# Pool gather loop of the edge convolutions: a fill of a scratch tile between successive row gathers

A Trainium2 kernel in raw Bass, reviewed for correctness before it was run.

## The reference

~~~python
import numpy as np
import jax
import jax.numpy as jnp
def _softmax(x, axis=-1):
    return jax.nn.softmax(x, axis=axis)
def _gelu(x):
    return jax.nn.gelu(x, approximate=True)
def _silu(x):
    return jax.nn.silu(x)
def _sigmoid(x):
    return jax.nn.sigmoid(x)
def _layernorm(x, axis=-1, eps=1e-05):
    m = jnp.mean(x, axis=axis, keepdims=True)
    v = jnp.var(x, axis=axis, keepdims=True)
    return (x - m) / jnp.sqrt(v + eps)
def _scatter_add(tgt, idx, src, axis=0):
    return tgt.at[idx].add(src)
def _segment_sum(src, seg, n):
    return jax.ops.segment_sum(src, seg, n)
kernel_name = 'mk_gnn_resnorm_d4_gnn_r16_5ee241'
def setup_inputs(seed: int=0):
    np.random.seed(seed)
    _w = jnp.asarray
    def _rec_inputs():
        import jax
        import jax.numpy as jnp
        _gk = jax.random.key(seed)
        x = -0.0004402 + 1 * jax.random.normal(jax.random.fold_in(_gk, 1), (6250, 16), jnp.float32)
        src = jax.random.randint(jax.random.fold_in(_gk, 2), (200000,), 0, 6250, jnp.int32)
        dst = jnp.minimum((6250 * jax.random.uniform(jax.random.fold_in(_gk, 3), (200000,)) ** 2.0).astype(jnp.int32), 99999)
        _o = jnp.argsort(dst, stable=True)
        src = src[_o]
        dst = dst[_o]
        edge_attr_16 = -3.57403e-05 + 0.999761 * jax.random.normal(jax.random.fold_in(_gk, 12), (200000, 16), jnp.float32)
        edge_attr_8 = -5.3897e-05 + 0.999841 * jax.random.normal(jax.random.fold_in(_gk, 13), (200000, 8), jnp.float32)
        edge_type_8 = jax.random.randint(jax.random.fold_in(_gk, 15), (200000,), 0, 8, jnp.int32)
        node_vec1 = -0.00472126 + 0.997171 * jax.random.normal(jax.random.fold_in(_gk, 16), (6250, 1), jnp.float32)
        return (x, src, dst, edge_attr_16, edge_attr_8, edge_type_8, node_vec1)
    x, src, dst, edge_attr_16, edge_attr_8, edge_type_8, node_vec1 = _rec_inputs()
    def _L0_gnn_setup():
        import jax, jax.numpy as jnp
        import numpy as np
        N_NODES = 1875
        N_EDGES = 18750
        IN_FEATS = 16
        OUT_FEATS = 16
        EDGE_DIM = 16
        key = jax.random.key(seed)
        ks = jax.random.split(key, 8)
        feat = jax.random.normal(ks[0], (N_NODES, IN_FEATS), dtype=jnp.float32)
        efeat = jax.random.normal(ks[1], (N_EDGES, EDGE_DIM), dtype=jnp.float32)
        W_msg = jax.random.normal(ks[2], (EDGE_DIM, IN_FEATS * OUT_FEATS), dtype=jnp.float32) * 0.1
        b_msg = jnp.zeros((IN_FEATS * OUT_FEATS,), dtype=jnp.float32)
        W_attn = jax.random.normal(ks[3], (EDGE_DIM, IN_FEATS * OUT_FEATS), dtype=jnp.float32) * 0.1
        b_attn = jnp.zeros((IN_FEATS * OUT_FEATS,), dtype=jnp.float32)
        src = jax.random.randint(ks[4], (N_EDGES,), 0, N_NODES, dtype=jnp.int32)
        dst = jax.random.randint(ks[5], (N_EDGES,), 0, N_NODES, dtype=jnp.int32)
        return {'feat': feat, 'efeat': efeat, 'W_msg': W_msg, 'b_msg': b_msg, 'W_attn': W_attn, 'b_attn': b_attn, 'src': src, 'dst': dst}
    _L0_gnn_all = _L0_gnn_setup()
    _L0_gnn_in = {k: v for k, v in _L0_gnn_all.items() if k in ('W_msg', 'b_msg', 'W_attn', 'b_attn')}
    del _L0_gnn_all
    def _L1_gnn_setup():
        import jax, jax.numpy as jnp
        import numpy as np
        NUM_ENTITIES = 6250
        NUM_RELATIONS = 8
        NUM_CLASSES = 16
        HIDDEN = 16
        NUM_EDGES = 200000
        def rgcn_conv(x, src, dst, edge_type, W, root, bias):
            num_nodes = x.shape[0]
            x_src = x[src]
            msg = jnp.zeros((src.shape[0], W.shape[2]), x.dtype)
            for r in range(NUM_RELATIONS):
                msg = msg + jnp.where((edge_type == r)[:, None], x_src @ W[r], jnp.zeros((), x.dtype))
            cnt = jnp.zeros((num_nodes, NUM_RELATIONS), x.dtype).at[dst, edge_type].add(1.0)
            norm = 1.0 / jnp.maximum(cnt[dst, edge_type], 1.0)
            agg = jax.ops.segment_sum(msg * norm[:, None], dst, num_segments=num_nodes)
            return agg + x @ root + bias
        key = jax.random.key(seed)
        ks = jax.random.split(key, 9)
        s = 1.0 / np.sqrt(HIDDEN)
        edge_index = jax.random.randint(ks[0], (2, NUM_EDGES), 0, NUM_ENTITIES, dtype=jnp.int32)
        edge_type = jax.random.randint(ks[1], (NUM_EDGES,), 0, NUM_RELATIONS, dtype=jnp.int32)
        return {'embed': jax.random.normal(ks[2], (NUM_ENTITIES, HIDDEN), jnp.float32), 'W1': jax.random.normal(ks[3], (NUM_RELATIONS, HIDDEN, HIDDEN), jnp.float32) * s, 'root1': jax.random.normal(ks[4], (HIDDEN, HIDDEN), jnp.float32) * s, 'b1': jnp.zeros((HIDDEN,), jnp.float32), 'W2': jax.random.normal(ks[5], (NUM_RELATIONS, HIDDEN, NUM_CLASSES), jnp.float32) * s, 'root2': jax.random.normal(ks[6], (HIDDEN, NUM_CLASSES), jnp.float32) * s, 'b2': jnp.zeros((NUM_CLASSES,), jnp.float32), 'edge_index': edge_index, 'edge_type': edge_type}
    _L1_gnn_all = _L1_gnn_setup()
    _L1_gnn_in = {k: v for k, v in _L1_gnn_all.items() if k in ('W1', 'root1', 'b1', 'W2', 'root2', 'b2')}
    del _L1_gnn_all
    def _L2_gnn_setup():
        import jax, jax.numpy as jnp
        import numpy as np
        N_NODES = 6250
        N_EDGES = 200000
        D_NODE = 16
        D_EDGE = 8
        D_HIDDEN = 16
        key = jax.random.key(seed)
        ks = jax.random.split(key, 8)
        node_features = jax.random.normal(ks[0], (N_NODES, D_NODE), dtype=jnp.float32)
        edge_attr_e3nn = jax.random.normal(ks[1], (N_EDGES, D_EDGE), dtype=jnp.float32)
        node_attr_scalar_raw = jax.random.normal(ks[2], (N_NODES, 1), dtype=jnp.float32)
        W_msg_tp = jax.random.normal(ks[3], (D_NODE, D_EDGE, D_HIDDEN), dtype=jnp.float32)
        W_msg_lin = jax.random.normal(ks[4], (D_HIDDEN, D_HIDDEN), dtype=jnp.float32)
        W_upd_tp = jax.random.normal(ks[5], (D_NODE, D_HIDDEN, D_HIDDEN), dtype=jnp.float32)
        W_upd_lin = jax.random.normal(ks[6], (D_HIDDEN, D_NODE), dtype=jnp.float32)
        edge_index = jax.random.randint(ks[7], (2, N_EDGES), 0, N_NODES, dtype=jnp.int64)
        return {'node_features': node_features, 'edge_attr_e3nn': edge_attr_e3nn, 'node_attr_scalar_raw': node_attr_scalar_raw, 'W_msg_tp': W_msg_tp, 'W_msg_lin': W_msg_lin, 'W_upd_tp': W_upd_tp, 'W_upd_lin': W_upd_lin, 'edge_index': edge_index}
    _L2_gnn_all = _L2_gnn_setup()
    _L2_gnn_in = {k: v for k, v in _L2_gnn_all.items() if k in ('W_msg_tp', 'W_msg_lin', 'W_upd_tp', 'W_upd_lin')}
    del _L2_gnn_all
    def _L3_gnn_setup():
        import jax, jax.numpy as jnp
        import numpy as np
        N_NODES = 3125
        N_EDGES = 25000
        D = 16
        E_FEAT = 8
        N_LAYERS = 3
        BN_EPS = 1e-05
        def _nnconv(x, src, dst, edge_attr, ew, eb, rw, rb):
            W = (edge_attr @ ew + eb).reshape(edge_attr.shape[0], x.shape[1], rw.shape[1])
            xj = x[src]
            msg = jnp.einsum('ei,eio->eo', xj, W)
            agg = jax.ops.segment_sum(msg, dst, num_segments=x.shape[0])
            return agg + x @ rw + rb
        def _batchnorm(x, gamma, beta):
            mean = jnp.mean(x, axis=0)
            var = jnp.mean(jnp.square(x - mean), axis=0)
            return (x - mean) * jax.lax.rsqrt(var + BN_EPS) * gamma + beta
        key = jax.random.key(seed)
        ks = jax.random.split(key, 12)
        x = jax.random.normal(ks[0], (N_NODES, D), dtype=jnp.float32)
        edge_index = jax.random.randint(ks[1], (2, N_EDGES), 0, N_NODES, dtype=jnp.int64)
        edge_attr = jax.random.normal(ks[2], (N_EDGES, E_FEAT), dtype=jnp.float32)
        s = 0.1
        edge_w = jax.random.normal(ks[3], (N_LAYERS, E_FEAT, D * D), dtype=jnp.float32) * s
        edge_b = jax.random.normal(ks[4], (N_LAYERS, D * D), dtype=jnp.float32) * s
        root_w = jax.random.normal(ks[5], (N_LAYERS, D, D), dtype=jnp.float32) * s
        root_b = jax.random.normal(ks[6], (N_LAYERS, D), dtype=jnp.float32) * s
        bn_gamma = jnp.ones((N_LAYERS - 1, D), dtype=jnp.float32)
        bn_beta = jnp.zeros((N_LAYERS - 1, D), dtype=jnp.float32)
        pred_w = jax.random.normal(ks[7], (D, D), dtype=jnp.float32) * s
        pred_b = jax.random.normal(ks[8], (D,), dtype=jnp.float32) * s
        return {'x': x, 'edge_index': edge_index, 'edge_attr': edge_attr, 'edge_w': edge_w, 'edge_b': edge_b, 'root_w': root_w, 'root_b': root_b, 'bn_gamma': bn_gamma, 'bn_beta': bn_beta, 'pred_w': pred_w, 'pred_b': pred_b}
    _L3_gnn_all = _L3_gnn_setup()
    _L3_gnn_in = {k: v for k, v in _L3_gnn_all.items() if k in ('edge_w', 'edge_b', 'root_w', 'root_b', 'bn_gamma', 'bn_beta', 'pred_w', 'pred_b')}
    del _L3_gnn_all
    return {'x': x, 'src': src, 'dst': dst, 'edge_attr_16': edge_attr_16, 'edge_attr_8': edge_attr_8, 'edge_type_8': edge_type_8, 'node_vec1': node_vec1, 'L0_gnn_W_msg': _L0_gnn_in['W_msg'], 'L0_gnn_b_msg': _L0_gnn_in['b_msg'], 'L0_gnn_W_attn': _L0_gnn_in['W_attn'], 'L0_gnn_b_attn': _L0_gnn_in['b_attn'], 'L1_gnn_W1': _L1_gnn_in['W1'], 'L1_gnn_root1': _L1_gnn_in['root1'], 'L1_gnn_b1': _L1_gnn_in['b1'], 'L1_gnn_W2': _L1_gnn_in['W2'], 'L1_gnn_root2': _L1_gnn_in['root2'], 'L1_gnn_b2': _L1_gnn_in['b2'], 'L2_gnn_W_msg_tp': _L2_gnn_in['W_msg_tp'], 'L2_gnn_W_msg_lin': _L2_gnn_in['W_msg_lin'], 'L2_gnn_W_upd_tp': _L2_gnn_in['W_upd_tp'], 'L2_gnn_W_upd_lin': _L2_gnn_in['W_upd_lin'], 'L3_gnn_edge_w': _L3_gnn_in['edge_w'], 'L3_gnn_edge_b': _L3_gnn_in['edge_b'], 'L3_gnn_root_w': _L3_gnn_in['root_w'], 'L3_gnn_root_b': _L3_gnn_in['root_b'], 'L3_gnn_bn_gamma': _L3_gnn_in['bn_gamma'], 'L3_gnn_bn_beta': _L3_gnn_in['bn_beta'], 'L3_gnn_pred_w': _L3_gnn_in['pred_w'], 'L3_gnn_pred_b': _L3_gnn_in['pred_b']}
def reference(x, src, dst, edge_attr_16, edge_attr_8, edge_type_8, node_vec1, L0_gnn_W_msg, L0_gnn_b_msg, L0_gnn_W_attn, L0_gnn_b_attn, L1_gnn_W1, L1_gnn_root1, L1_gnn_b1, L1_gnn_W2, L1_gnn_root2, L1_gnn_b2, L2_gnn_W_msg_tp, L2_gnn_W_msg_lin, L2_gnn_W_upd_tp, L2_gnn_W_upd_lin, L3_gnn_edge_w, L3_gnn_edge_b, L3_gnn_root_w, L3_gnn_root_b, L3_gnn_bn_gamma, L3_gnn_bn_beta, L3_gnn_pred_w, L3_gnn_pred_b):
    import jax
    import jax.numpy as jnp
    def _L0_gnn_ref(feat, efeat, W_msg, b_msg, W_attn, b_attn, src, dst):
        import jax, jax.numpy as jnp
        import numpy as np
        N_NODES = 1875
        N_EDGES = 18750
        IN_FEATS = 16
        OUT_FEATS = 16
        EDGE_DIM = 16
        N, in_f = feat.shape
        E = efeat.shape[0]
        w_m = (efeat @ W_msg + b_msg).reshape(E, in_f, -1)
        w_a = (efeat @ W_attn + b_attn).reshape(E, in_f, -1)
        h_src = feat[src][:, :, None]
        e1 = w_m * h_src
        e2 = w_a * h_src
        seg_max = jax.ops.segment_max(e2, dst, num_segments=N)
        ex = jnp.exp(e2 - seg_max[dst])
        denom = jax.ops.segment_sum(ex, dst, num_segments=N)
        attn = ex / denom[dst]
        ft = jax.ops.segment_sum(e1 * attn, dst, num_segments=N)
        return ft.sum(axis=1)
    def _L1_gnn_ref(embed, W1, root1, b1, W2, root2, b2, edge_index, edge_type):
        import jax, jax.numpy as jnp
        import numpy as np
        NUM_ENTITIES = 6250
        NUM_RELATIONS = 8
        NUM_CLASSES = 16
        HIDDEN = 16
        NUM_EDGES = 200000
        def rgcn_conv(x, src, dst, edge_type, W, root, bias):
            num_nodes = x.shape[0]
            x_src = x[src]
            msg = jnp.zeros((src.shape[0], W.shape[2]), x.dtype)
            for r in range(NUM_RELATIONS):
                msg = msg + jnp.where((edge_type == r)[:, None], x_src @ W[r], jnp.zeros((), x.dtype))
            cnt = jnp.zeros((num_nodes, NUM_RELATIONS), x.dtype).at[dst, edge_type].add(1.0)
            norm = 1.0 / jnp.maximum(cnt[dst, edge_type], 1.0)
            agg = jax.ops.segment_sum(msg * norm[:, None], dst, num_segments=num_nodes)
            return agg + x @ root + bias
        src, dst = (edge_index[0], edge_index[1])
        h = rgcn_conv(embed, src, dst, edge_type, W1, root1, b1)
        h = jax.nn.relu(h)
        h = rgcn_conv(h, src, dst, edge_type, W2, root2, b2)
        return jax.nn.log_softmax(h, axis=1)
    def _L2_gnn_ref(node_features, edge_attr_e3nn, node_attr_scalar_raw, W_msg_tp, W_msg_lin, W_upd_tp, W_upd_lin, edge_index):
        import jax, jax.numpy as jnp
        import numpy as np
        N_NODES = 6250
        N_EDGES = 200000
        D_NODE = 16
        D_EDGE = 8
        D_HIDDEN = 16
        n_nodes = node_features.shape[0]
        row = edge_index[0]
        col = edge_index[1]
        norm_msg_tp = 1.0 / np.float32(np.sqrt(D_NODE * D_EDGE))
        norm_upd_tp = 1.0 / np.float32(np.sqrt(D_NODE * D_HIDDEN))
        norm_lin = 1.0 / np.float32(np.sqrt(D_HIDDEN))
        x_j = node_features[col]
        m = jnp.einsum('ei,ej,ijh->eh', x_j, edge_attr_e3nn, W_msg_tp) * norm_msg_tp
        m = jax.nn.silu(m)
        m = m @ W_msg_lin * norm_lin
        agg = jax.ops.segment_sum(m, row, num_segments=n_nodes)
        u = jnp.einsum('ni,nh,ihk->nk', node_features, agg, W_upd_tp) * norm_upd_tp
        u = jax.nn.silu(u)
        u = u @ W_upd_lin * norm_lin
        return node_features + u
    def _L3_gnn_ref(x, edge_index, edge_attr, edge_w, edge_b, root_w, root_b, bn_gamma, bn_beta, pred_w, pred_b):
        import jax, jax.numpy as jnp
        import numpy as np
        N_NODES = 3125
        N_EDGES = 25000
        D = 16
        E_FEAT = 8
        N_LAYERS = 3
        BN_EPS = 1e-05
        def _nnconv(x, src, dst, edge_attr, ew, eb, rw, rb):
            W = (edge_attr @ ew + eb).reshape(edge_attr.shape[0], x.shape[1], rw.shape[1])
            xj = x[src]
            msg = jnp.einsum('ei,eio->eo', xj, W)
            agg = jax.ops.segment_sum(msg, dst, num_segments=x.shape[0])
            return agg + x @ rw + rb
        def _batchnorm(x, gamma, beta):
            mean = jnp.mean(x, axis=0)
            var = jnp.mean(jnp.square(x - mean), axis=0)
            return (x - mean) * jax.lax.rsqrt(var + BN_EPS) * gamma + beta
        src, dst = (edge_index[0], edge_index[1])
        h = x
        for i in range(N_LAYERS - 1):
            h = _nnconv(h, src, dst, edge_attr, edge_w[i], edge_b[i], root_w[i], root_b[i])
            h = _batchnorm(h, bn_gamma[i], bn_beta[i])
            h = jax.nn.relu(h)
        h = _nnconv(h, src, dst, edge_attr, edge_w[-1], edge_b[-1], root_w[-1], root_b[-1])
        h = jax.nn.relu(h)
        return h @ pred_w + pred_b
    edge_index = jnp.stack([src, dst])
    x = _layernorm(x + _L0_gnn_ref(x, edge_attr_16, L0_gnn_W_msg, L0_gnn_b_msg, L0_gnn_W_attn, L0_gnn_b_attn, src, dst), axis=-1)
    x = _layernorm(x + _L1_gnn_ref(x, L1_gnn_W1, L1_gnn_root1, L1_gnn_b1, L1_gnn_W2, L1_gnn_root2, L1_gnn_b2, edge_index, edge_type_8), axis=-1)
    x = _layernorm(x + _L2_gnn_ref(x, edge_attr_8, node_vec1, L2_gnn_W_msg_tp, L2_gnn_W_msg_lin, L2_gnn_W_upd_tp, L2_gnn_W_upd_lin, edge_index), axis=-1)
    x = _layernorm(x + _L3_gnn_ref(x, edge_index, edge_attr_8, L3_gnn_edge_w, L3_gnn_edge_b, L3_gnn_root_w, L3_gnn_root_b, L3_gnn_bn_gamma, L3_gnn_bn_beta, L3_gnn_pred_w, L3_gnn_pred_b), axis=-1)
    return x
_drawn_inputs = setup_inputs
def setup_inputs(seed=0):
    import zlib
    import numpy as np
    out = dict(_drawn_inputs(seed))
    spreads = {'L0_gnn_b_msg': (0.0, 0.1),
     'L0_gnn_b_attn': (0.0, 0.1),
     'L1_gnn_b1': (0.0, 0.1),
     'L1_gnn_b2': (0.0, 0.469),
     'L3_gnn_bn_gamma': (1.0, 0.2),
     'L3_gnn_bn_beta': (0.0, 0.1)}
    factors = {'L3_gnn_root_b': 5.091}
    for name, (base, spread) in spreads.items():
        noise = np.random.default_rng([zlib.crc32(name.encode()), seed]).standard_normal(out[name].shape)
        drawn = base * np.exp(spread * noise) if base else spread * noise
        out[name] = jnp.asarray(drawn.astype(out[name].dtype))
    for name, factor in factors.items():
        out[name] = (out[name] * factor).astype(out[name].dtype)
    return out
~~~

## The kernel before

This version passed the check below.

Parts that the change does not touch are left out, as marked.

~~~python
from contextlib import ExitStack
import concourse.bass as bass
from concourse import mybir
F32 = mybir.dt.float32
I32 = mybir.dt.int32
I16 = mybir.dt.int16
BF16 = mybir.dt.bfloat16
F32R = mybir.dt.float32r
ALU = mybir.AluOpType
ACT = mybir.ActivationFunctionType
X = mybir.AxisListType.X
N, D = 6250, 16
EDGES, E = 200000, 200704
NP, NJ, JT = 6272, 56, 49
CH, T = 128, 1568
C2 = D * D
U0 = 4
LASTS = 49
TB0, NB0 = 8, 196
TB, NB = 28, 56
BIG = 1e30
SKIP = 1 << 20
A7 = 784
PG, NPG = 512, 13
TBC, NBC = 56, 28
NG, HG = 24, 8
NPK = TBC - NG
A9, KT = 7, 7
EPS = 1e-5
TWO = range(2)
# ... lines 31 to 85 left out
def program(nc, io, out):
    ctx = ExitStack()
    with ctx:
        def sem(name):
            return ctx.enter_context(nc.semaphore(name))
# ... lines 91 to 95 left out
        def sb(name, shape, dt=F32, c=ctx):
            return c.enter_context(nc.sbuf_tensor(name, shape, dt))
        def dram(name, shape, dt=F32):
            return nc.dram_tensor(name, shape, dt, kind="Internal").ap()
        V, S, PE, PO, SP = nc.vector, nc.scalar, nc.tensor, nc.gpsimd, nc.sync
# ... lines 101 to 144 left out
        PS = ctx.enter_context(nc.psum_tensor("PS", [128, 8, 512], F32))
# ... lines 146 to 170 left out
        NT = (T + 127) // 128
        pT = sb("pT", [128, NT, 2, 128], I16, setup)
        wd = [min(128, T - 128 * k) for k in range(NT)]
        FULL = 128 * (NT - 1)
# ... lines 175 to 346 left out
        L = ExitStack()
# ... lines 348 to 356 left out
        M = [sb(f"M{k}", [CH, TB0, C2], F32, L) for k in TWO]
        ST = [sb(f"ST{k}", [CH, 2, TB0, C2], F32, L) for k in range(U0)]
        minus = sb("minus_ident", [128, 128], F32, L)
        e2 = sb("e2", [CH, TB0, C2], F32, L)
        PX = [sb(f"PX{k}", [CH, 2, TB0, C2], F32, L) for k in range(U0)]
# ... lines 362 to 424 left out
        OWN = 4
# ... lines 426 to 576 left out
        def l0_vector():
# ... lines 578 to 611 left out
            def exp_by_source(b):
                P = PX[b.k]
# ... lines 614 to 627 left out
            def messages(b, half):
                ts = slice(4 * half, 4 * half + 4)
                P = PX[b.k]
# ... lines 631 to 793 left out
        L = ExitStack()
# ... lines 795 to 905 left out
        L = ExitStack()
# ... lines 907 to 1119 left out
                    mm = PE.matmul(PS[:, at + q, 0:2 * R * D], xT[:, 128 * k:128 * k + 128],
                                   wide[:, 2 * q:2 * q + 2, :].rearrange("p s n -> p (s n)"))
                mm.then_inc(*tab_ps.up())
        def expand_nodes(name, x, weights, hold):
            L = ExitStack()
            wide = sb(f"{name}wide", [128, 8, 8 * D], F32, hold)
            rows = sb(f"{name}rows", [128, NJ, 8 * D], F32, L)
            every_sync(weights, None)
            wide_vector(8, wide)
            expand_vector(8, rows, None)
            expand_sync(table8, rows)
            expand_tensor(8, x, wide)
            nc.all_engine_barrier()
            L.close()
            return wide
        c_ix, c_co, c_st = pair("c_ix"), pair("c_co"), pair("c_st")
        h_ra, h_rb = pair("h_ra"), pair("h_rb")
        c_ix, c_co, c_st, h_ra, h_rb = ([Since(x) for x in two_] for two_ in (c_ix, c_co, c_st, h_ra, h_rb))
        c_sc, c_pr, c_al, c_tr, c_msg = (Since(sem(n)) for n in ("c_sc", "c_pr", "c_al", "c_tr", "c_msg"))
        c_kp, c_cr, c_run, c_tp = (Since(sem(n)) for n in ("c_kp", "c_cr", "c_run", "c_tp"))
        h_oh, h_cv, h_g, h_mk, h_sel = (Since(sem(n)) for n in ("h_oh", "h_cv", "h_pg", "h_mk", "h_sel"))
        c_gs = [[Since(x) for x in pair(n)] for n in ("c_typed_rows", "c_rows")]
        h_ld = [Since(x) for x in l_st]
        for x in h_ld:
            x.base = 32 * NB0 // U0
        LOOP = dict(n=NBC, tb=TBC)
        def conv(no, name, edge, weights, always=None):
            L, early, expanding = ExitStack(), ExitStack(), ExitStack()
            both = always is not None
            R = 9 if both else 8
            make = no == 0 and not both
            Y0 = 0 if both else NG
            NSC, NTR = (6, 13) if both else (0, 6)
            index_c = src_c if both else typed
            table = table9 if both else table8.rearrange("n (r o) -> (n r) o", o=D)
            ix, co, hb, ra, rb2, wide, rows_x = [], [], [], [], [], [], []
            yr, yg, run, turned, kp, hot_ = [], [], [], [], [], []
            def early_buffers():
                for k in TWO:
                    ix.append(sb(f"{name}ix{k}", [CH, NG], I32, early))
                    co.append(sb(f"{name}co{k}", [CH, TBC - Y0, 8], F32, early))
                    ra.append(sb(f"{name}ra{k}", [128, 2048], I16, early))
                    if make:
                        rb2.append(sb(f"{name}rb{k}", [128, 2048], I16, early))
                for k in range(4):
                    hb.append(sb(f"{name}hb{k}", [128, 2 if make else 1, KT, 512], BF16, early))
                wide.append(sb(f"{name}wide", [128, 8, R * D], F32, expanding))
                rows_x.append(sb(f"{name}rows", [128, NJ, R * D], F32, expanding))
            def buffers():
                for k in TWO:
                    if not both:
                        yr.append(sb(f"{name}yr{k}", [CH, NG, D], F32, L))
                    yg.append(sb(f"{name}yg{k}", [CH, TBC - Y0, R * D], F32, L))
                    run.append(sb(f"{name}run{k}", [CH, D, TBC], F32, L))
                    turned.append(sb(f"{name}turned{k}", [CH, TBC, D], F32, L))
                    kp.append(sb(f"{name}kp{k}", [CH, D, TBC], F32, L))
                    hot_.append(sb(f"{name}hot{k}", [128, KT, 512], F32R, L))
            def kept(q):
                return True
            LAG = 2 if both else 1
            mx = [dstf[0:A9 * D, 512 * k:512 * k + 512] for k in range(1 + LAG)]
            c_g = c_gs[both]
            sums_c = sums[0:E, :].rearrange("(p t) f -> p t f", p=CH)
            KEPT = 16 * sum(kept(q) for q in TWO)
            def groups(b, more):
                return b.count(HG, more)
            def some(b, first, n):
                return bass.ds(b.i * (2 * TBC) + b.k * TBC + first, n)
            def weighed(q):
                bank = (6, 0)[q % 2]
                return PS[:, bank:bank + 2, :].rearrange("p g (t c) -> p (g t) c", c=256)
            def rows(b, half, from_):
                return from_[some(b, NG + 16 * half, 16), :].rearrange("(a t) c -> a (t c)", a=1).to_broadcast([128, 2048])
            def load_low(b, half):
                if not make:
                    return
                if due(n := b.on(-1).count(4 * KT, 2 * KT * half + 2 * KT)):
                    SP.wait_ge(*h_oh.at(n))
                    SP.nop(nofuse=True)
                SP.dma_start(rb2[half][:, :], rows(b, half, pick_b)).then_inc(h_rb[half].sem, 16)
            def load_high(b, half):
                if due(n := groups(b.on(-1), 4 * half + 4)):
                    SP.wait_ge(*h_mk.at(n))
                    SP.nop(nofuse=True)
                SP.dma_start(ra[half][:, :], rows(b, half, pick_a)).then_inc(h_ra[half].sem, 16)
            def load_ix(b):
                if due(n := b.slot(16 * NG, 0)):
                    SP.wait_ge(*c_g[b.k].at(n))
                    SP.nop(nofuse=True)
                SP.dma_start(ix[b.k][:, :], index_c[:, some(b, 0, NG)]).then_inc(c_ix[b.k].sem, 16)
            def load_co(b):
                if due(n := groups(b.on(-2), HG)):
                    SP.wait_ge(*c_pr.at(n))
                    SP.nop(nofuse=True)
                    if both:
                        SP.wait_ge(*c_sc.at(b.on(-2).count(NSC, NSC)))
                        SP.nop(nofuse=True)
                SP.dma_start(co[b.k][:, :, :], edge[:, some(b, Y0, TBC - Y0), :]).then_inc(c_co[b.k].sem, 16)
            def conv_sync():
                def store_sums(b):
                    SP.wait_ge(*c_tp.at(b.count(1, 1)))
                    SP.nop(nofuse=True)
                    SP.dma_start(sums_c[:, b.cols(), :], turned[b.k][:, :, :]).then_inc(c_st[b.k].sem, 16)
                def first(b):
                    for half in TWO:
                        load_low(b.on(1), half)
                        load_high(b.on(1), half)
                def body(b):
                    more = b.on(2).exists()
                    if more:
                        load_ix(b.on(2))
                        load_low(b.on(2), 0)
                    if b.on(-1).exists():
                        store_sums(b.on(-1))
                    if more:
                        load_co(b.on(2))
                        load_high(b.on(2), 0)
                        load_low(b.on(2), 1)
                        load_high(b.on(2), 1)
                loop(SP, body, **LOOP, first=first, last=store_sums)
                for k in TWO:
                    SP.wait_ge(*c_st[k].at(16 * NBC // 2))
            def conv_pool():
                def gather(b):
                    PO.wait_ge(*c_ix[b.k].at(b.slot(16, 16)))
                    PO.nop(nofuse=True)
                    if due(n := b.on(-2).count(2, 1)):
                        PO.wait_ge(*c_msg.at(n))
                        PO.nop(nofuse=True)
                    for q in range(NG):
                        to = yg[b.k][:, q, :] if both else yr[b.k][:, q, :]
                        PO.indirect_dma_start(to, None, table, bass.IndirectOffsetOnAxis(ap=ix[b.k][:, q:q + 1], axis=0))\
                            .then_inc(c_g[b.k].sem, 16)
                loop(PO, gather, **LOOP)
            def conv_tensor():
                def pick_rows(b, q, m0, m1):
                    if m0 == 0:
                        PE.wait_ge(*h_cv.at(groups(b, q + 1)))
                        if due(m := groups(b, q - 1)):
                            PE.wait_ge(*h_mk.at(m))
                    for m in range(m0, m1):
                        mm = PE.matmul(PS[0:A9 * D, 4 + q % 2, :], parts[:, m % 2, m // 2, :],
                                       hot_[q % 2][:, m // 2, :], start=(m == 0), stop=(m == 2 * KT - 1))
                    if m0 < m1 == 2 * KT:
                        mm.then_inc(h_g.sem, 1)
                def weigh_rows(b, q):
                    PE.wait_ge(*h_mk.at(groups(b, q + 1)))
                    if due(n := groups(b, q - 1)):
                        PE.wait_ge(*(c_al if both else c_pr).at(n))
                    for r in range(4):
                        mm = PE.matmul(weighed(q)[:, r, 0:R * D], mx[q % (1 + LAG)][:, 128 * r:128 * r + 128],
                                       every[0:A9 * D, 0:R, :].rearrange("p r o -> p (r o)"))
                    mm.then_inc(h_sel.sem, 1)
                def steps(nx, b):
                    at = 2 * KT if both else 9
                    for q in range(HG):
                        if nx:
                            pick_rows(nx, q, 0, at)
                        if q < LAG:
                            if b:
                                weigh_rows(b, HG - LAG + q)
                        elif nx:
                            weigh_rows(nx, q - LAG)
                        if nx:
                            pick_rows(nx, q, at, 2 * KT)
                def first(b):
                    steps(b, None)
                def body(b):
                    steps(b.on(1) if b.on(1).exists() else None, b)
                loop(PE, body, **LOOP, first=first)
            def stored_rows(b, q):
                rows = hots_d[bass.ds(b.i * HG + (b.k * (HG // 2) + q // 2), 1), :, q % 2, :, :]
                return rows.rearrange("a p c e -> (a p) c e")
            def keep_rows(b, q):
                if make and kept(q):
                    S.dma_start(stored_rows(b, q), hb[q // 2][:, q % 2, :, :]).then_inc(h_ld[q // 2].sem, 16)
            def load_rows(b, q):
                if q >= HG:
                    b, q = b.on(1), q - HG
                if make or not kept(q) or not b.exists():
                    return
                if due(n := groups(b, q - 3)):
                    S.wait_ge(*h_cv.at(n))
                S.dma_start(hb[q % 4][:, 0, :, :], stored_rows(b, q)).then_inc(h_ld[q % 4].sem, 16)
            def conv_scalar():
                def widen(b, q):
                    if make or not kept(q):
                        S.wait_ge(*h_oh.at(b.count(4 * KT, KT * (q // 2) + KT)))
                    else:
                        S.wait_ge(*h_ld[q % 4].at(b.count(32, 16 * (q // 4) + 16)))
                    if due(n := groups(b, q - 1)):
                        S.wait_ge(*h_g.at(n))
                    S.activation(hot_[q % 2][:, :, :], hb[q // 2 if make else q % 4][:, q % 2 if make else 0, :, :], ACT.Copy)\
                        .then_inc(h_cv.sem, 1)
                    keep_rows(b, q)
                def copy_always(b, q):
                    if both:
                        S.wait_ge(*c_pr.at(groups(b, q + 1)))
                        S.activation(yg[b.k][:, NG + 4 * q:NG + 4 * q + 4, 8 * D:], weighed(q)[:, :, 8 * D:9 * D], ACT.Copy)\
                            .then_inc(c_al.sem, 1)
                def keeps(b):
                    if due(n := b.on(-2).count(1, 1)):
                        S.wait_ge(*c_run.at(n))
                    S.activation(kp[b.k][:, :, 1:], bc(keep[:, some(b, 1, TBC - 1)], D, 1), ACT.Copy).then_inc(c_kp.sem, 1)
                def turn(b):
                    S.wait_ge(*c_run.at(b.count(1, 1)))
                    if due(n := b.slot(16, 0)):
                        S.wait_ge(*c_st[b.k].at(n))
                    S.activation(turned[b.k][:, :, :], run[b.k][:, :, :].rearrange("p f t -> p t f"), ACT.Copy)\
                        .then_inc(c_tp.sem, 1)
                def steps(nx, b):
                    for p in range(HG):
                        if p < HG - 1:
                            if nx:
                                widen(nx, p + 1)
                        elif nx and nx.on(1).exists():
                            widen(nx.on(1), 0)
                        if nx:
                            load_rows(nx, p + 4)
                        if p < 3 and b:
                            copy_always(b, HG - 3 + p)
                        if p == 1 and b and b.on(-1).exists():
                            turn(b.on(-1))
                        if p == 2 and b:
                            keeps(b)
                        if p > 2 and nx:
                            copy_always(nx, p - 3)
                def first(b):
                    widen(b, 0)
                    steps(b, None)
                def body(b):
                    steps(b.on(1) if b.on(1).exists() else None, b)
                loop(S, body, **LOOP, first=first, last=turn)
                if make:
                    for k in range(4):
                        S.wait_ge(*h_ld[k].at(KEPT * NBC))
            def conv_vector():
                def one_hot(b, j, c):
                    if j > 3:
                        b, j = b.on(1), j - 4
                    if not make or not b.exists():
                        return
                    at = 1024 * (j % 2)
                    if c == 0:
                        if j % 2 == 0:
                            V.wait_ge(*h_rb[j // 2].at(b.count(16, 16)))
                        if due(n := groups(b, 2 * j - 6)):
                            V.wait_ge(*h_cv.at(n))
                        if due(n := b.count(KEPT, 0)):
                            V.wait_ge(*h_ld[j].at(n))
                    to, of = hb[j][:, :, c, :], rb2[j // 2][:, at:at + 1024].rearrange("p (g e) -> p g e", g=2)
                    V.tensor_scalar(to, of, pick[:, c:c + 1], None, ALU.is_equal).then_inc(h_oh.sem, 1)
                def one_hots(nx, p, n):
                    if nx and n < 3 + p % 2:
                        one_hot(nx, (p + 3) // 2 if p % 2 else (p + 2) // 2, n if p % 2 else 4 + n)
                def mask(b, q):
                    if q % 4 == 0:
                        V.wait_ge(*h_ra[q // 4].at(b.count(16, 16)))
                    V.wait_ge(*h_g.at(groups(b, q + 1)))
                    if due(n := groups(b, q - 1 if q < 2 else q - LAG)):
                        V.wait_ge(*h_sel.at(n))
# ... lines 1381 to 1450 left out
                                        ALU.mult).then_inc(c_msg.sem, 1)
                    elif k < 5:
                        V.wait_ge(*c_pr.at(groups(b, 2 * k)))
                        halve(b, slice(8 * k - 8, 8 * k), 4 * D)
                    elif k < 7:
                        n = k - 5
                        V.wait_ge(*c_tr.at(b.count(NTR, 2 + 2 * n)))
                        halve(b, slice(16 * n, 16 * n + 16), 2 * D)
                    elif k == 7:
                        V.wait_ge(*c_tr.at(b.count(NTR, 6)))
                        V.tensor_tensor(by_feature(b, slice(NG, TBC)), y[:, :, 0:D], y[:, :, D:2 * D], ALU.add)\
                            .then_inc(c_msg.sem, 1)
                    elif k == 8:
                        carry_in(b)
                    elif k == 9:
                        by_destination(b)
                def carry_in(b):
                    V.wait_ge(*c_msg.at(b.count(2, 2)))
                    if due(n := b.count(1, 0)):
                        V.wait_ge(*c_run.at(n))
                    V.scalar_tensor_tensor(out=run[b.k][:, :, 0], in0=run[1 - b.k][:, :, TBC - 1], scalar=keep[:, some(b, 0, 1)],
                                           in1=run[b.k][:, :, 0], op0=ALU.mult, op1=ALU.add).then_inc(c_cr.sem, 1)
                def by_destination(b):
                    V.wait_ge(*c_cr.at(b.count(1, 1)))
                    V.wait_ge(*c_kp.at(b.count(1, 1)))
                    sums_ = run[b.k][:, :, :].rearrange("p f t -> p (f t)")
                    V.tensor_tensor_scan(sums_, kp[b.k][:, :, :].rearrange("p f t -> p (f t)"), sums_, 0.0, ALU.mult, ALU.add)\
                        .then_inc(c_run.sem, 1)
                def steps(nx, b):
                    for p in range(HG):
                        if both and p < 3:
                            if b:
                                scale_picked(b, HG - 3 + p)
                        elif both and nx:
                            scale_picked(nx, p - 3)
                        one_hots(nx, p, 0)
                        if b:
                            if both:
                                add_both(b, 3 * p)
                            else:
                                add_typed(b, p)
                        one_hots(nx, p, 1)
                        if b and both:
                            add_both(b, 3 * p + 1)
                        one_hots(nx, p, 2)
                        if b and both:
                            add_both(b, 3 * p + 2)
                        one_hots(nx, p, 3)
                        if both:
                            pass
                        elif p == 0:
                            if b:
                                scale_picked(b, HG - 1)
                        elif nx:
                            scale_picked(nx, p - 1)
                        if nx:
                            mask(nx, p)
                    if b and not both:
                        add_typed(b, 8)
                        add_typed(b, 9)
                def first(b):
                    for c in range(KT):
                        one_hot(b, 0, c)
                    for c in range(4):
                        one_hot(b, 1, c)
                    steps(b, None)
                def body(b):
                    steps(b.on(1) if b.on(1).exists() else None, b)
                loop(V, body, **LOOP, first=first)
            def carry_tensor():
                PE.wait_ge(*c_run.at(NBC))
                PE.matmul(PS[0:CH, 4, 0:D], before[:, :], run[1][:, :, TBC - 1]).then_inc(*before_ps.up())
            def carry_vector():
                V.wait_ge(*before_ps.next())
                V.tensor_scalar(carried[:, :], PS[0:CH, 4, 0:D], ends_here[:, 0:1], None, ALU.mult).then_inc(*vd.up())
                V.wait_ge(*vd.now())
            def ends_pool():
                for j in range(JT):
                    PO.indirect_dma_start(agg[:, j, :], None, sums,
                                          bass.IndirectOffsetOnAxis(ap=end_idx[:, j:j + 1], axis=0)).then_inc(s_agg, 16)
            def prepare():
                early_buffers()
                b = Blk(0, 0, NBC, TBC)
                every_sync(weights, always)
                load_ix(b)
                for half in TWO:
                    load_low(b, half)
                    load_high(b, half)
                load_ix(b.on(1))
                for k in TWO:
                    load_co(b.on(k))
                for q in range(4):
                    load_rows(b, q)
                wide_vector(R, wide[0])
            def expand(x):
                expand_vector(R, rows_x[0], x)
                expand_sync(table9 if both else table8, rows_x[0])
                expand_tensor(R, x, wide[0])
                nc.all_engine_barrier()
                expanding.close()
            def whole():
                buffers()
                for k in TWO:
                    V.memset(run[k][:, :, :], 0.0).then_inc(*vd.up())
                    V.memset(kp[k][:, :, 0:1], 0.0).then_inc(*vd.up())
                V.wait_ge(*vd.now())
                conv_sync()
                conv_pool()
                conv_tensor()
                conv_scalar()
                conv_vector()
                carry_tensor()
                carry_vector()
                for of in c_ix + c_co + c_st:
                    of.base += 16 * NBC // 2
                for of in h_ra + make * h_rb:
                    of.base += 16 * NBC
                for of in h_ld:
                    of.base += 32 * NBC
                for of in c_g:
                    of.base += 16 * NG * NBC // 2
                for of, per in ((c_sc, NSC), (c_pr, HG), (c_al, HG * both), (c_tr, NTR), (c_msg, 2), (c_kp, 1), (c_cr, 1), (c_run, 1),
                                (c_tp, 1), (h_oh, 4 * KT * make), (h_cv, HG), (h_g, HG), (h_mk, HG), (h_sel, HG)):
                    of.base += per * NBC
                nc.all_engine_barrier()
                L.close()
                early.close()
                ends_pool()
            return prepare, expand, whole
        chunk_x = sb("chunk_first_row", [CH, D])
        x_done, x_kept, x_put = again(full_up), again(src_in), again(lasts_in)
        def begin_vector():
            V.wait_ge(*vd.now())
            V.nop().then_inc(*x_done.up())
        def begin_sync():
            SP.wait_ge(*x_done.now())
            SP.nop(nofuse=True)
            SP.dma_start(x_rows.rearrange("(j p) f -> p j f", p=128), xn[:, 0:JT, :]).then_inc(*x_kept.up(16))
        def begin_pool():
            PO.wait_ge(*x_done.now())
            PO.nop(nofuse=True)
            for j in range(JT):
                PO.indirect_dma_start(x_first, bass.IndirectOffsetOnAxis(ap=begin_idx[:, j:j + 1], axis=0), xn[:, j, :], None,
                                      bounds_check=lim_s, oob_is_err=False).then_inc(*x_put.up(16))
            PO.wait_ge(*x_kept.now())
            PO.nop(nofuse=True)
            PO.indirect_dma_start(chunk_x[:, :], None, x_rows, bass.IndirectOffsetOnAxis(ap=first_idx[:, 0:1], axis=0))\
                .then_inc(*x_put.up(16))
            PO.wait_ge(*x_put.now())
        def conv_by_source(wide):
            L = ExitStack()
            G, HT, HX = TB // 4, TB // 2, TB // 4
            GX = HX * D
            ix = [sb(f"mix{k}", [CH, HT], I32, L) for k in TWO]
            yg = [sb(f"myg{k}", [CH, TB, 8 * D], F32, L) for k in TWO]
            co = [sb(f"mco{k}", [CH, TB, 8], F32, L) for k in TWO]
            xf = [sb(f"mxf{k}", [CH, TB, D], F32, L) for k in TWO]
            xr = [sb(f"mxr{k}", [CH, D, TB], F32, L) for k in TWO]
            kx = [sb(f"mkx{k}", [CH, D, TB], F32, L) for k in TWO]
            xs = sb("mxs", [CH, HT, D], F32, L)
            xt = sb("mxt", [128, 2, 128], F32, L)
            mp = sb("mp", [CH, TB, D], F32, L)
            ms = sb("ms", [CH, TB, D], F32, L)
            mhl = [sb(f"mhl{k}", [CH, TB, 2, D], F32, L) for k in TWO]
            mkb = [sb(f"mkb{k}", [CH, TB, 2 * 8], F32, L) for k in TWO]
            bst = [sb(f"bst{k}", [CH, TB], F32, L) for k in TWO]
            hb = [sb(f"mhb{k}", [CH, 2, A7], BF16, L) for k in range(4)]
            hr = [sb(f"mhr{k}", [CH, 2, A7], F32R, L) for k in range(4)]
            lhs = [sb(f"lhs{k}", [CH, 4, 2, 128], F32R, L) for k in TWO]
            io8 = sb("io8", [CH, 2 * 8], F32, L)
            iob = sb("iob", [CH, A7], I16, L)
            zz = sb("zz", [CH, A7], BF16, L)
            big = sb("big", [128, A7], F32, L)
            nm = sb("nm", [128, 7, 128], F32, L)
            m_ix, m_g, m_co, m_xf = pair("m_ix"), pair("m_g"), pair("m_co"), pair("m_xf")
            c_kx, c_xr, c_fill, c_xs, c_turn, c_xt, c_y = (sem(n) for n in ("m_kx", "m_xr", "m_fill", "m_xs", "m_x_turned", "m_xt", "m_y"))
            c_pr, c_tr, c_ms, c_sp = (sem(n) for n in ("m_pr", "m_tr", "m_ms", "m_sp"))
            c_mk, c_bk, c_hot, c_wd, c_lhs, c_ag = (sem(n) for n in ("m_mk", "m_bk", "m_hot", "m_wd", "m_lhs", "m_ag"))
            m_iota, m_zero, m_end, m_big = again(consts), again(block_up), again(flags_up), again(init_up)
            m_turn, m_nm, m_out, m_in = again(t2v), again(v2s), again(pick_out), again(x_in)
            dst_cols = io["dst"].rearrange("(p t) -> p t", p=CH)
            x_cols = x_first.rearrange("(p t) f -> p t f", p=CH)
            x_ps = PS[0:GX, 4, 0:256]
            def y_ps(h):
                return PS[:, 2 * h:2 * h + 2, :].rearrange("p b c -> p (b c)")[:, 0:HX * 8 * D]
            def first_pool():
                PO.iota(io8[:, :], pattern=[[0, 2], [1, 8]], base=0, channel_multiplier=0,
                        allow_small_or_imprecise_dtypes=True).then_inc(*m_iota.up())
                PO.iota(iob[:, :], pattern=[[1, A7]], base=0, channel_multiplier=0,
                        allow_small_or_imprecise_dtypes=True).then_inc(*m_iota.up())
            def first_vector():
                V.memset(zz[:, :], 0.0).then_inc(*m_zero.up())
                for k in TWO:
                    V.memset(kx[k][:, :, 0:1], 0.0).then_inc(*vd.up())
                V.wait_ge(*vd.now())
                V.wait_ge(*m_iota.next(2))
            def first_tensor():
                PE.wait_ge(*m_zero.next())
                for k in TWO:
                    PE.matmul(PS[:, 6 + k, 0:A7 // 2], zz[:, 0:128], zz[:, 0:A7 // 2], start=True, stop=False)
            def m_sync():
                def load_xf(b):
                    if due(n := b.on(-2).count(1, 1)):
                        SP.wait_ge(c_xr, n)
                        SP.nop(nofuse=True)
                    SP.dma_start(xf[b.k][:, :, :], x_cols[:, b.cols(), :]).then_inc(m_xf[b.k], 16)
                def load_ix(b):
                    if due(n := b.slot(16 * HT, 0)):
                        SP.wait_ge(m_g[b.k], n)
                        SP.nop(nofuse=True)
                    SP.dma_start(ix[b.k][:, :], dst_cols[:, bass.ds(b.i * (2 * TB) + b.k * TB, HT)]).then_inc(m_ix[b.k], 16)
                def load_co(b):
                    if due(n := b.on(-2).count(3, 3)):
                        SP.wait_ge(c_pr, n)
                        SP.nop(nofuse=True)
                    SP.dma_start(co[b.k][:, :, :], ea8_c[:, b.cols(), :]).then_inc(m_co[b.k], 16)
                def first(b):
                    for k in TWO:
                        load_xf(b.on(k))
                        load_ix(b.on(k))
                        load_co(b.on(k))
                    load_xf(b.on(2))
                def body(b):
                    if b.on(3).exists():
                        load_xf(b.on(3))
                    if b.on(2).exists():
                        load_ix(b.on(2))
                        load_co(b.on(2))
                loop(SP, body, NB, TB, first=first, tail=2)
            def m_pool():
                def gather(b):
                    PO.wait_ge(m_ix[b.k], b.slot(16, 16))
                    if due(n := b.on(-2).count(3, 3)):
                        PO.wait_ge(c_tr, n)
                    PO.nop(nofuse=True)
                    for q in range(HT):
                        PO.indirect_dma_start(yg[b.k][:, q, :], None, table8,
                                              bass.IndirectOffsetOnAxis(ap=ix[b.k][:, q:q + 1], axis=0)).then_inc(m_g[b.k], 16)
                loop(PO, gather, NB, TB)
            def m_tensor():
                def turn_x(b):
                    PE.wait_ge(c_xs, b.count(1, 1))
                    if due(n := b.count(1, 0)):
                        PE.wait_ge(c_xt, n)
                    for h in TWO:
                        mm = PE.transpose(x_ps[:, 128 * h:128 * h + 128],
                                          xs[:, HX * h:HX * h + HX, :].rearrange("p t f -> p (t f)"), ident[:, :])
                    mm.then_inc(c_turn, 1)
                def rows_of(b, h):
                    if h == 0:
                        PE.wait_ge(c_xt, b.count(1, 1))
                    if due(n := b.on(-1).count(3, h + 1)):
                        PE.wait_ge(c_pr, n)
                    for t0, t1 in ((0, 4), (4, HX)):
                        mm = PE.matmul(y_ps(h)[:, t0 * 128:t1 * 128], xt[0:GX, h, :],
                                       wide[0:GX, t0:t1, :].rearrange("p t n -> p (t n)"))
                    mm.then_inc(c_y, 1)
                def spread(b, q):
                    PE.wait_ge(c_lhs, b.count(G, q + 1))
                    for two in TWO:
                        j = 2 * q + two
# ... lines 1712 to 2000 left out
        STEPS = (JT + 1) // 2
# ... lines 2002 to 2152 left out
NAMES = ['x', 'src', 'dst', 'edge_attr_16', 'edge_attr_8', 'edge_type_8',
# ... lines 2154 to 2158 left out
def kernel(**inputs):
# ... lines 2160 to 2165 left out
    for name in NAMES:
# ... lines 2167 to 2176 left out
        if name == "dst":
            lasts = np.ascontiguousarray(arr[31::32].reshape(CH, LASTS))
            arrays["in_dst_lasts"] = lasts
            io["dst_lasts"] = nc.dram_tensor("in_dst_lasts", lasts.shape, mybir.dt.from_np(lasts.dtype), kind="ExternalInput").ap()
        arrays["in_" + name] = arr
        io[name] = nc.dram_tensor("in_" + name, arr.shape, mybir.dt.from_np(arr.dtype), kind="ExternalInput").ap()
    out = nc.dram_tensor("out", (N, D), F32, kind="ExternalOutput").ap()
# ... lines 2184 to 2187 left out
~~~

## The change

The convolution's Pool program issues 24 indirect row gathers per block, back to back. The change puts a short Pool memset of a dedicated 128 by 256 scratch tile in front of each gather, so that descriptor generation is spread out in time. The scratch tile is allocated once, next to `chunk_x`, and nothing else uses it. The gathers, their semaphores and the data they bring in stay as they were.

~~~diff
--- before.py
+++ after.py
@@ -1246,8 +1246,9 @@
                     if due(n := b.on(-2).count(2, 1)):
                         PO.wait_ge(*c_msg.at(n))
                         PO.nop(nofuse=True)
                     for q in range(NG):
+                        PO.memset(spaced[:, :], 0.0)
                         to = yg[b.k][:, q, :] if both else yr[b.k][:, q, :]
                         PO.indirect_dma_start(to, None, table, bass.IndirectOffsetOnAxis(ap=ix[b.k][:, q:q + 1], axis=0))\
                             .then_inc(c_g[b.k].sem, 16)
                 loop(PO, gather, **LOOP)
@@ -1577,8 +1578,9 @@
                 early.close()
                 ends_pool()
             return prepare, expand, whole
         chunk_x = sb("chunk_first_row", [CH, D])
+        spaced = sb("spaced", [CH, 256])
         x_done, x_kept, x_put = again(full_up), again(src_in), again(lasts_in)
         def begin_vector():
             V.wait_ge(*vd.now())
             V.nop().then_inc(*x_done.up())
~~~

## The check

The check is the build for the chip, then a run in the instruction-level simulator with its race detector on. The run must end, and the outputs must be finite and agree with the reference within bounds. The ways it can end:

A. it passes
B. a data race: two accesses to the same memory (SBUF, PSUM or DRAM) that nothing orders, a PSUM bank conflict among them
C. a semaphore race: a wait that different increments can meet, or an increment or clear that is not ordered with a wait and can change what the wait sees
D. deadlock or hang: instructions wait on each other for ever, whether the build finds the cycle, the simulator stops, or the run times out
E. NaN or inf turns up in an output or on the way
F. wrong values: finite, but they differ from the reference by more than the check allows
G. a read of memory that was never written or still holds another tile's data, or an access out of bounds
H. the build refuses the kernel: no space, an operand or instruction that the hardware rules do not allow, or a check of the builder such as low-precision accumulation
I. the chip stops the program with an error

## The review, before the run

The change adds one SBUF tensor, `spaced = sb("spaced", [CH, 256])`, and one instruction, `PO.memset(spaced[:, :], 0.0)`, inside `for q in range(NG)`. No wait, increment or operand of an existing instruction changes.

**Same-engine write after write on `spaced`.** This place deserves the least trust. Each block issues 24 memsets of the same 128 x 1 KiB. `LOOP` runs 28 blocks, so one convolution writes the tile 672 times. No memset has a `then_inc`, and no wait separates one from the next.

Only Pool writes the tile, and nothing reads it. The Trainium skill's GPSIMD reference gives core k partitions 16k to 16k+15 of every instruction. Its warning concerns an instruction that reads partitions another core wrote. Here each core rewrites only its own partitions, in its own program order, with the same zeros.

The remaining question is whether the race detector counts unsignalled write-after-write on one engine. `pick_rows` issues 14 matmuls into one PSUM region with only a final `then_inc`, and that passed. It is a TensorE precedent, so it does not fully settle Pool. The visible Vector code waits on its own semaphores, but the cases shown also have a read after write, as in `by_destination`.

**Gather ordering.** The index wait `PO.wait_ge(*c_ix[b.k].at(b.slot(16, 16)))` is pinned by `PO.nop(nofuse=True)`. The `c_msg` wait that frees the destination buffer is pinned the same way. Both precede the loop over `q`, so the memset cannot take a wait away from a DMA. Each gather reads `ix[b.k]` and writes `yg` or `yr`; neither overlaps `spaced`.

**Semaphore counts.** `c_g[b.k]` still rises by 16 per gather, 16 * 24 per block. `load_ix` still waits on `b.slot(16 * NG, 0)`. The base still advances by `16 * NG * NBC // 2`. The memset increments nothing, so every count matches the passing version.

**Deadlock.** The memset waits for nothing, so it adds no edge to the wait graph. It delays Pool by a short fixed time. Consumers wait on semaphore values, so later gathers only cost time. VectorE may contend for the shared SBUF port, but that lock is released when each instruction ends.

**SBUF space.** The tile adds 1 KiB per partition for the rest of the program. The `make` convolution holds the following in bytes:
- `hb`: 57344.
- `yg`: 32768.
- `hot_`: 28672.
- `run`, `turned` and `kp`: 21504 together.
- `ra` and `rb2`: 16384 together.
- `yr`, `co` and `ix`: about 5300 together.

The total is about 162 kB. The `both` form comes to about 155 kB. The skill's SBUF page gives roughly 208 KiB usable, or 213 kB. About 50 kB remains for persistent tensors, many of them out of view. Visible uses such as `keep`, `dstf`, `parts`, `xn` and `agg` suggest 30 to 40 kB. One more KiB very likely fits, but the hidden allocations prevent certainty.

**Shifted addresses and reuse.** Later tensors may move by 1 KiB. Visible scopes are released after `nc.all_engine_barrier()`, as in `expand` and `whole`, so reuse does not rely on exact placement. The barrier in `expand` also separates the first memset from earlier owners of those bytes, assuming `expand` precedes `whole`.

**Name lookup.** `spaced` is bound in `program` after `conv` is defined. `gather` runs only when `whole()` is called, and no visible `conv` call precedes the binding. The closure therefore finds it.

**Operand rules.** An fp32 Pool memset to 128 SBUF partitions is legal. It touches no PSUM.

**Values and reads.** `spaced` is never read, so no NaN and no changed numerics can come from it. The outputs depend on the same instructions as before.

Chances: A 64%, B 21%, C 1%, D 2%, E 1%, F 1%, G 1%, H 8%, I 1%.

Forecast: A

## The result

The version failed with a data race.

~~~text
RaceCondition: Single-core race (core 0)
WRITE(spaced) without proper synchronization with prior op WRITE(spaced) which is Pool instruction #1794, but this WRITE is only synchronized with Pool instructions through #1793.
Prior Instruction I-5248 :  PL Memset out=[dt.float32@spaced_set:[[256, 128], [1, 256]]] mode=Const constant=0 
Current Instruction I-5252 :  PL Memset out=[dt.float32@spaced_set:[[256, 128], [1, 256]]] mode=Const constant=0 
~~~

## The repair

A later version passed the same check. Against the failing version:

~~~diff
--- before.py
+++ after.py
@@ -1241,19 +1241,23 @@
                     SP.wait_ge(*c_st[k].at(16 * NBC // 2))
             def conv_pool():
                 def gather(b):
                     PO.wait_ge(*c_ix[b.k].at(b.slot(16, 16)))
                     PO.nop(nofuse=True)
                     if due(n := b.on(-2).count(2, 1)):
                         PO.wait_ge(*c_msg.at(n))
                         PO.nop(nofuse=True)
                     for q in range(NG):
-                        PO.memset(spaced[:, :], 0.0)
+                        n = q // 3 - 3
+                        paced = ((h_mk, n), (h_sel, n - LAG + 1), (h_cv, n + 2))[q % 3]
+                        if due(n := groups(b, paced[1])):
+                            PO.wait_ge(*paced[0].at(n))
+                            PO.nop(nofuse=True)
                         to = yg[b.k][:, q, :] if both else yr[b.k][:, q, :]
                         PO.indirect_dma_start(to, None, table, bass.IndirectOffsetOnAxis(ap=ix[b.k][:, q:q + 1], axis=0))\
                             .then_inc(c_g[b.k].sem, 16)
                 loop(PO, gather, **LOOP)
             def conv_tensor():
                 def pick_rows(b, q, m0, m1):
                     if m0 == 0:
                         PE.wait_ge(*h_cv.at(groups(b, q + 1)))
                         if due(m := groups(b, q - 1)):
@@ -1573,19 +1577,18 @@
                 for of, per in ((c_sc, NSC), (c_pr, HG), (c_al, HG * both), (c_tr, NTR), (c_msg, 2), (c_kp, 1), (c_cr, 1), (c_run, 1),
                                 (c_tp, 1), (h_oh, 4 * KT * make), (h_cv, HG), (h_g, HG), (h_mk, HG), (h_sel, HG)):
                     of.base += per * NBC
                 nc.all_engine_barrier()
                 L.close()
                 early.close()
                 ends_pool()
             return prepare, expand, whole
         chunk_x = sb("chunk_first_row", [CH, D])
-        spaced = sb("spaced", [CH, 256])
         x_done, x_kept, x_put = again(full_up), again(src_in), again(lasts_in)
         def begin_vector():
             V.wait_ge(*vd.now())
             V.nop().then_inc(*x_done.up())
         def begin_sync():
             SP.wait_ge(*x_done.now())
             SP.nop(nofuse=True)
             SP.dma_start(x_rows.rearrange("(j p) f -> p j f", p=128), xn[:, 0:JT, :]).then_inc(*x_kept.up(16))
         def begin_pool():
~~~

## Which parts matter

Each of these was run through the same check:

- only the part of the repair at lines 1250 to 1250 (from `PO.memset(spaced[:, :], 0.0)`) of the failing version: passed the check

## Why

The fault is the one inserted line, `PO.memset(spaced[:, :], 0.0)`, inside `for q in range(NG):`. `NG` is 24, so each call of `gather` writes the same 128 x 256 fp32 tile 24 times. The memset carries no `then_inc`. Between one memset and the next, Pool only issues an `indirect_dma_start`, whose completion adds 16 to `c_g[b.k].sem`. Inside the `q` loop Pool waits on nothing.

The waits on `c_ix` and `c_msg` come before the loop. They order the index tile and the destination tile for the whole trip. They say nothing about memsets issued after them.

The message fits this. Both instructions are Pool memsets to `spaced_set`, with the same access pattern and the same constant. The earlier one is Pool instruction #1794, and the later one is synchronized only "through #1793". So the last Pool instruction known to be finished is the one just before the earlier memset. Nothing later established that #1794 itself was done. Issue order on the Pool queue did not count as an ordering of the two writes, and neither did the gather between them.

Within one call of `gather`, 23 adjacent pairs have this form. Two calls in a row add another pair, from the last memset of one to the first of the next. No signal comes from the memset there either. The message names one pair only, and it does not say which `q` or which block it was.

The repair deletes the memset and puts paced waits in its place. For each `q` it picks `h_mk`, `h_sel` or `h_cv`, waits on a group count where one is due, and pins the wait with `PO.nop(nofuse=True)`. With the memset gone, nothing writes `spaced`, so the race is cured and not merely hidden.

The hunk at line 1250 passed on its own, so the other hunk, which removes `spaced = sb("spaced", [CH, 256])`, plays no part in the cure. The allocation alone is harmless.

The new waits were run only together with the deletion. The version before the change had neither memset nor waits in this loop, and it passed. The deletion is therefore what removes the race. The waits appear to space the gathers by the progress of the other engines, which needs no memory write.

A version that keeps the memset could give it a `then_inc` and have Pool wait for that count before the next one (not run). Separate tiles per `q` would only move the conflict to the next block, unless a wait orders that as well (not run).

The evidence does not settle whether any of the existing waits in front of the loop would have ordered the memsets of two different blocks. It also does not show whether anything else was wrong behind the first report, though the passing part suggests not.

## On a chip

Harm on a chip is unlikely: every memset writes the same zeros and no code reads `spaced`, so any order leaves the same bytes and the outputs do not depend on them. The Trainium skill's GPSIMD reference says consecutive Pool instructions do not synchronise the eight cores, but each core serves its own 16 partitions, so its stale-read case does not arise here. This rests on the code and that page; no chip run is shown.

## The review in hindsight

The review found the right place. It called the writes to `spaced` the spot that "deserves the least trust" and noted that no memset has a `then_inc` and no wait separates them. It then forecast A, with 21% on B.

The step that went wrong is the precedent: "`pick_rows` issues 14 matmuls into one PSUM region with only a final `then_inc`, and that passed." The review admitted that this does not fully settle Pool, yet leaned on it. The precedent is about TensorE, for which the Trainium skill's PSUM page says matmuls start and complete in program order. For Pool, its GPSIMD page says completion does not hold back the next instruction.

The review also argued from harm: same core, same zeros, no reader. That answers what the chip would compute. The check asks whether two accesses are ordered.

The printed code also offered cases that point the other way. ScalarE rewrites `hot_[q % 2]` in `widen` only after a wait on `h_g`, and `kp[b.k]` in `keeps` only after a wait on `c_run`. Pool itself refills `yg[b.k]` or `yr[b.k]` only after `PO.wait_ge(*c_msg.at(n))`. These buffers all have a reader, so none of the cases isolates a write after a write. Still, no printed Pool code before the change is seen to rewrite the same SBUF bytes without a wait or a barrier, so no SBUF precedent on Pool supported the exemption.

## What to carry to other kernels

When an instruction that writes a fixed scratch tile is put into a loop, treat each trip's write as a conflict with the previous trip's, even on one engine (TensorE's matmuls apart), with equal values and no reader. Look for a wait or an explicit drain that orders the earlier write before the next write; issue order on Pool did not satisfy the race detector here. A precedent from TensorE's matmuls did not carry over to Pool. To space out work in time, a wait on another engine's progress needs no scratch memory and adds no write to order, but it adds an edge to the wait graph that has to be checked for deadlock.
